# A change to a kernel

A Trainium2 kernel in raw Bass. Each change is traced through the code before it is run; then its result is given, and at the end why.

## The inputs

From the reference program:

~~~python
kernel_name = 'mk_gps_d1_gnn_r8_0a5db4'
~~~

The reference program's inputs, by name, type and shape:

~~~text
x: float32 [1250, 1024]
src: int32 [40000]
dst: int32 [40000]
L0_gnn_W_self0: float32 [1024, 1024]
L0_gnn_W_neigh0: float32 [1024, 1024]
L0_gnn_b0: float32 [1024]
L0_gnn_W_self1: float32 [1024, 1024]
L0_gnn_W_neigh1: float32 [1024, 1024]
L0_gnn_b1: float32 [1024]
L0_mix_Wq: float32 [1024, 1024]
L0_mix_Wk: float32 [1024, 1024]
L0_mix_Wv: float32 [1024, 1024]
L0_mix_proj: float32 [1024, 256]
L0_ffn_Wq: float32 [4, 1024, 1024]
L0_ffn_bq: float32 [4, 1024]
L0_ffn_Wk: float32 [4, 1024, 1024]
L0_ffn_bk: float32 [4, 1024]
L0_ffn_Wv: float32 [4, 1024, 1024]
L0_ffn_bv: float32 [4, 1024]
L0_ffn_Wg1: float32 [1024, 128]
L0_ffn_bg1: float32 [128]
L0_ffn_Wg2: float32 [128, 4]
L0_ffn_bg2: float32 [4]
L0_ffn_Wo: float32 [1024, 1024]
L0_ffn_bo: float32 [1024]
~~~

## The kernel

This version passes the check below. Parts that the changes do not touch are left out, as marked.

~~~python
import concourse.bass as bass
from concourse import mybir
from contextlib import ExitStack
class Count:
    def __init__(self):
        self.n, self.turn, self.per = 0, None, 0
    def add(self):
        self.n += 1
        return self.n if self.turn is None else self.turn * self.per + self.n
    def enter(self, turn, per):
        self.turn, self.per, self.start = turn, per, self.n
    def leave(self, turns):
        assert self.n - self.start == self.per, (self.n - self.start, self.per)
# ... lines 14 to 20 stand in the diff
    u32 = mybir.dt.uint32
    ALU, ACT, AX = mybir.AluOpType, mybir.ActivationFunctionType, mybir.AxisListType
    ds = bass.ds
    R, D = x.shape
    T = 125
    NT = R // T
    KB = D // 128
# ... lines 28 to 33 left out
    PB = PF_ // 128
    DW = 32
    NW = -(-R // DW)
    AW = NW * DW
    KW = NT * DW
    NE = fWq.shape[0]
    H, HD = 16, 64
    WQ = 256
    NQ = D // WQ
    CH = [(0, 418), (418, 416), (834, 416)]
    CM = CH[0][1]
# ... lines 45 to 55 left out
    SCH = [(0, 512), (512, 512), (1024, R - 1024)]
    SCALE = 0.125
    FAST_MAX = 4096.0
    assert R == NT * T and E == ET * T and ET == NG * GE and NW % 2 == 0
    ctx = ExitStack()
    with ctx:
        def sb(name, shape, dt=f32):
            return ctx.enter_context(nc.sbuf_tensor(name, shape, dt))
        def sem(name):
            return ctx.enter_context(nc.semaphore(name))
        ident = sb("ident", [128, 128])
# ... lines 67 to 73 stand in the diff
        st6 = sb("st6", [T, 2, 6])
        mv = sb("mv", [T, 8])
        stat = sb("stat", [T, NT, 2])
        zcol = sb("zcol", [T, 2])
        qkvb = sb("qkvb", [128, 3 * KB])
        pooled = sb("pooled", [128, NT, KB])
        pool8 = sb("pool8", [128, KB])
        gate = sb("gate", [1, 64])
        gidx = sb("gidx", [1, 8], u32)
        gidxf = sb("gidxf", [1, 8])
        hid = sb("hid", [128, 1])
        wsel = sb("wsel", [128, 2])
# ... lines 86 to 92 stand in the diff
        def at(name, shape, dt, offset):
            return nc.alloc_sbuf_tensor_at(name, shape, dt, offset=base_at + offset)
        XTh = at("XTh", [128, KB, R], f32r, 0)
        XTl = at("XTl", [128, KB, R], f32r, 40000)
        o = 80000
        Wst = at("Wst", [128, 2, KB // 2, WQ], f32, o)
        o += 8192
        Wh = [at(f"Wh{i}", [128, KB, WQ], f32r, o + 8192 * i) for i in range(2)]
        Wl = [at(f"Wl{i}", [128, KB, WQ], f32r, o + 16384 + 8192 * i) for i in range(2)]
        o += 32768
        G0 = o
# ... lines 104 to 106 left out
        iotw = at("iotw", [128, NW], f32, 18016)
        pcol = at("pcol", [128, 2], f32, 18176)
        gmm = at("gmm", [NG, 2], f32, 18208)
        cond = at("cond", [NG, 3, NW], f32, 18240)
        bnd = at("bnd", [NW, 2], f32, 18720)
        brow = at("brow", [1, 4, NW], f32, 18752)
        K0 = G0 + 77088
        slo = at("slo", [T, ET], f32, K0)
        key = at("key", [T, ET], f32, K0 + 1280)
        iot = at("iot", [128, KW], f16, K0 + 2560)
        tk = at("tk", [128, NW], f32, K0 + 3200)
        zw = at("zw", [T, 128], bf16, K0 + 3360)
        bint = at("bint", [1, 2, NW], i32, K0 + 3616)
# ... lines 120 to 126 stand in the diff
        Mkl = at("Mkl", [128, KB, PF_], f32r, G0 + 24576)
        L = G0 + 32768
        prh = at("prh", [128, KB, PF_], f32r, L)
        prl = at("prl", [128, KB, PF_], f32r, L + 8192)
        prf = at("prf", [128, KB, PF_], f32, L + 16384)
        xs = at("xs", [T, 2, D], f32, L + 24576)
        xn = at("xn", [T, 2, D], f32, L + 32768)
        xnh = [at(f"xnh{i}", [T, D], f32r, L + 4096 * i) for i in range(2)]
        xnl = [at(f"xnl{i}", [T, D], f32r, L + 8192 + 4096 * i) for i in range(2)]
        kph = at("kph", [T, 2, PF_], f32r, L + 16384)
        kpl = at("kpl", [T, 2, PF_], f32r, L + 18432)
        qph = at("qph", [128, PB, R], f32r, L)
        qpl = at("qpl", [128, PB, R], f32r, L + 10016)
# ... lines 140 to 143 left out
        kvh = at("kvh", [128, PB, D], f32r, G0 + 16384)
        kvl = at("kvl", [128, PB, D], f32r, G0 + 24576)
        xr = at("xr", [T, 2, D], f32, G0)
        bt2 = at("bt2", [T, 2, 512], f32, G0 + 8192)
        b1B = at("b1B", [T, D], f32, G0 + 12288)
# ... lines 149 to 170 stand in the diff
        KH = [at(f"KH{i}", [128, R], f32r, QK0[i]) for i in range(HB)]
        QS = [at(f"QS{i}", [128, R], f32r, QK0[i] + 5024) for i in range(HB)]
        KM = [at(f"KM{i}", [HD + 2, R], f32r, QK0[i] + 10048) for i in range(HB)]
        QM = [at(f"QM{i}", [HD + 2, R], f32r, QK0[i] + 15072) for i in range(HB)]
# ... lines 175 to 182 left out
        x2r = at("x2r", [T, 4, WQ], f32, V0)
        ot = at("ot", [T, 4, WQ], f32, V0 + 4096)
        boB = at("boB", [T, D], f32, V0 + 8192)
        ps = ctx.enter_context(nc.psum_tensor("ps", [128, 8 * 512], f32))
        def bank(i, p=128, n=512, c=0):
            return ps[0:p, 512 * i + c:512 * i + c + n]
        names = ["Mq", "Mk", "GT", "QP", "KV", "NUM", "Y0", "S0", "HT", "Y1", "S1", "X2", "Q", "K", "V", "O"]
        tiles = [KB, KB, 4, PB * 3, 4 * PB, 2 * NT, 4 * NT, 3 * KB, 3 * KB, 4 * NT, 4 * NT, 2 * NT, 3 * KB, 3 * KB,
                 4 * NT, 4 * NT]
        split = {"Mq", "Mk", "GT", "KV", "Y0", "Y1", "Q", "K", "V"}
        N, HI, STORED = {}, {}, {}
        n = h = 0
        st = 16
        for name, m in zip(names, tiles):
            N[name], HI[name], STORED[name] = n, h, st
            n += m
# ... lines 199 to 205 stand in the diff
        SIZE = dict(zip(names, tiles))
        def slot_free(ph, u, i):
            k = ORDER.index(ph)
            before = 0 if k == 0 else N[ORDER[k - 1]] + SIZE[ORDER[k - 1]] * (3 + u) // 4
# ... lines 210 to 213 left out
        WIN_Y0 = list(range(2, 2 * NT, 3))
        NS0 = NW // 2 - len(WIN_Y0)
        WIN_S0 = [list(range(j * NS0 // 12, (j + 1) * NS0 // 12)) for j in range(12)]
        assert len(WIN_Y0) % 2 == 0 and NS0 % 2 == 0
        WRDY = {k: 4 * i for i, k in enumerate(["Mq", "Mk", "Y0", "S0", "Y1", "S1", "Q", "K", "V", "O"])}
# ... lines 219 to 233 left out
        s_done = sem("s_done")
        s_st = [sem(f"s_st{k}") for k in range(4)]
        s_dve = sem("s_dve")
# ... lines 237 to 240 left out
        s_bnd = sem("s_bnd")
        s_oh = sem("s_oh")
        s_ohfree = sem("s_ohfree")
        s_win = sem("s_win")
# ... lines 245 to 250 stand in the diff
        s_x = [sem(f"s_x{k}") for k in range(2)]
        s_xn = sem("s_xn")
        s_xg = sem("s_xg")
        s_xh = sem("s_xh")
# ... lines 255 to 270 left out
        s_bt = [sem(f"s_bt{k}") for k in range(2)]
        s_b1 = sem("s_b1")
        s_y0 = [sem(f"s_y0{k}") for k in range(2)]
        s_s0 = [sem(f"s_s0{k}") for k in range(2)]
# ... lines 275 to 282 stand in the diff
        s_x2n = sem("s_x2n")
        s_pool = sem("s_pool")
        s_gmm = sem("s_gmm")
# ... lines 286 to 312 left out
        def _(sp):
            for k in range(4):
                sp.sem_inc(s_st[k], 16)
# ... lines 316 to 326 left out
            for t in range(NT + 1):
                if t < NT:
                    if t >= 2:
                        sp.wait_ge(s_done, 4 + N["NUM"] + 2 * (t - 1))
                    sp.dma_start(xr[:, t % 2, :], xt[t, :, :]).then_inc(s_xr[t % 2], 16)
                if t >= 1:
                    for c in range(2):
                        sp.wait_ge(s_done, 4 + N["NUM"] + 2 * (t - 1) + c + 1)
                        sp.dma_start(base[(t - 1) * T:t * T, 512 * c:512 * c + 512], bt2[:, c, :])\
                          .then_inc(s_bt[c], 16)
            def store_cols(ph, outs, tb, per_quarter_blocks=2):
                with sp.Fori(0, 2) as i:
                    for j in range(12):
                        u, b, c = j // 6, j // 3 % 2, j % 3
                        c0, cn = CH[c]
                        slot = (N[ph] + j) % 4
                        sp.wait_ge(s_done, i * 12 + (4 + N[ph] + j + 1))
                        for o_, t_ in zip(outs, tb):
                            dst_ = o_[ds(i * 512 + (2 * u + b) * 128, 128), c0:c0 + cn]
                            sp.dma_start(dst_, t_[:, slot, 0:cn]).then_inc(s_st[slot], 16)
            def store_rows(ph, outs, tb):
                with sp.Fori(0, 2) as i:
                    for j in range(2 * NT):
                        u, t = j // NT, j % NT
                        slot = (N[ph] + j) % 4
                        sp.wait_ge(s_done, i * (2 * NT) + (4 + N[ph] + j + 1))
                        for o_, t_ in zip(outs, tb):
                            sp.dma_start(o_[t * T:(t + 1) * T, ds(i * 512 + u * WQ, WQ)], t_[0:T, slot, 0:WQ])\
                              .then_inc(s_st[slot], 16)
            def stored(ph_next):
                for k in range(4):
                    sp.wait_ge(s_st[k], STORED[ph_next])
            store_rows("Y0", [y0hi, y0lo], y0t)
            store_cols("S0", [s0T], [s0t])
            sp.wait_ge(s_winev, 2 + NW)
            sp.dma_start(adj.rearrange("(b p) d -> p b d", p=T), adjr[:, :, :].bitcast(f32)).then_inc(s_adj, 16)
            stored("HT")
            y0v = [a.rearrange("(s p) c -> p s c", p=T) for a in (y0hi, y0lo)]
            for blk in range(KB):
# ... lines 366 to 370 left out
                for c, (c0, cn) in enumerate(CH):
                    m = 3 * blk + c
                    if m >= 2:
                        sp.wait_ge(s_zt, m - 1)
                    elif m == 0:
# ... lines 376 to 395 stand in the diff
                    if t >= 2:
                        sp.wait_ge(s_acc, N["X2"] + 2 * (t - 1))
                    sp.dma_start(adt[t % 2][:, :, :].bitcast(f32), adv[:, :, t * T:(t + 1) * T])\
                      .then_inc(s_at[t % 2], 16)
                    if t >= 2:
                        sp.wait_ge(s_done, 4 + N["X2"] + 2 * (t - 1))
                    sp.dma_start(b2[:, t % 2, :], base[t * T:(t + 1) * T, :]).then_inc(s_b2[t % 2], 16)
                if t >= 1:
                    sp.wait_ge(s_done, 4 + N["X2"] + 2 * t)
                    sp.dma_start(x2d[(t - 1) * T:t * T, :], x2s[:, (t - 1) % 2, :]).then_inc(s_x2[(t - 1) % 2], 16)
                if t == 0:
                    sp.dma_start(wg1[:, :, :], Wg1.rearrange("(k p) n -> p k n", p=128)).then_inc(s_gw, 16)
                    sp.dma_start(wg2[:, :], Wg2).then_inc(s_gw, 16)
                    sp.dma_start(bgr[:, 0:NE], bg2.rearrange("(a n) -> a n", a=1)).then_inc(s_gw, 16)
                    with nc.allow_non_contiguous_dma(reason="one small column layout"):
                        sp.dma_start(bg1c[:, :], bg1.rearrange("(p a) -> p a", a=1)).then_inc(s_gw, 16)
            sp.wait_ge(s_acc, N["Q"])
            for k_, b_ in enumerate((fbq, fbk, fbv)):
                sp.dma_start(b3[:, k_, :], b_).then_inc(s_eb, 16)
            store_cols("Q", [qhi, qlo], ot2)
            store_cols("K", [khi, klo], ot2)
            store_rows("V", [vhi, vlo], ot2)
            stored("V")
            def load_qk(h):
                k, rows = h % HB, slice(h * HD, (h + 1) * HD)
                for d_, a_ in ((KH[k][0:HD], khi), (KH[k][HD:128], khi), (QS[k][0:HD], qhi), (QS[k][HD:128], qlo),
                               (KM[k][0:HD], klo), (QM[k][0:HD], qhi)):
                    sp.dma_start(d_.bitcast(f32), a_[rows, :]).then_inc(s_qk[k], 16)
            def load_v(h):
                k, cols = h % 2, slice(h * HD, (h + 1) * HD)
# ... lines 426 to 442 left out
            sp.dma_start(boB[:, :], bo.partition_broadcast(T)).then_inc(s_bo, 16)
            store_rows("O", [out], [ot])
            for k in range(4):
                sp.wait_ge(s_st[k], ST_END)
            sp.wait_ge(s_x2[0], 16 * (NT // 2))
            sp.wait_ge(s_x2[1], 16 * (NT // 2))
        @block.gpsimd
        def _(g):
# ... lines 451 to 455 left out
            g.affine_select(out=ident[:, :], in_=ident[:, :], compare_op=ALU.not_equal, fill=1.0,
                            base=0, pattern=[[-1, 128]], channel_multiplier=1).then_inc(s_const, 1)
            imp = dict(allow_small_or_imprecise_dtypes=True)
            g.iota(iot[:, :], pattern=[[1, KW]], base=0, channel_multiplier=0, **imp).then_inc(s_const, 1)
            g.iota(tk[:, :], pattern=[[KW, NW]], base=0, channel_multiplier=0, **imp).then_inc(s_const, 1)
            g.iota(iotw[:, :], pattern=[[1, NW]], base=0, channel_multiplier=0, **imp).then_inc(s_const, 1)
            g.iota(iot4[:, :], pattern=[[1, NE]], base=0, channel_multiplier=0, **imp).then_inc(s_const, 1)
            g.iota(pcol[:, 0:1], pattern=[[0, 1]], base=NG, channel_multiplier=-1, **imp).then_inc(s_const, 1)
            g.iota(pcol[:, 1:2], pattern=[[0, 1]], base=1, channel_multiplier=1, **imp).then_inc(s_const, 1)
# ... lines 465 to 506 left out
            g.wait_ge(s_wready, 2 * WRDY["Y0"] + 2)
            for j in range(4):
                if j:
                    g.wait_ge(s_wt, 4 * j)
                g.dma_start(wst_rows, mWv[j * WQ:(j + 1) * WQ, :].rearrange("(e p) n -> p e n", p=128))\
                 .then_inc(s_wv, 16)
            g.wait_ge(s_wt, 16)
            quarters("Y0", W_neigh0, 8)
            quarters("S0", W_self0, 12)
            quarters("Y1", W_neigh1, 16)
            quarters("S1", W_self1, 20)
            g.wait_ge(s_gate, 1)
            e1 = g.value_load(gidx[0:1, 0:1], min_val=0, max_val=NE - 1)
            e2 = g.value_load(gidx[0:1, 1:2], min_val=0, max_val=NE - 1)
            def expert_load(q, kh):
                wv = (fWq, fWk, fWv)[q // 4].rearrange("e (k p) n -> p e k n", p=128)
                for a, e in enumerate((e1, e2)):
                    g.dma_start(wst2[:, kh, a, :, :], wv[:, ds(e, 1), 4 * kh:4 * kh + 4, q % 4 * WQ:(q % 4 + 1) * WQ]
# ... lines 525 to 530 stand in the diff
                    if kh == 0:
                        g.wait_ge(s_acc, slot_free("QKV"[q // 4], q % 2, q % 4 // 2))
                    gp[0] += 1
                    split_half(wst2[:, kh, 0, :, :], q % 2, kh, gp[0])
                    if q < 11:
                        g.wait_ge(s_wready, 2 * WRDY["Q"] + 2 + 2 * q + kh + 1)
                        expert_load(q + 1, kh)
            g.wait_ge(s_acc, N["O"])
            for k in range(4):
                g.wait_ge(s_st[k], STORED["O"])
# ... lines 541 to 547 left out
            def odd_lows(i, hh):
                for q in range(UN):
                    n = hh * UN + q
                    if q % 2:
                        cn = CH[q // NT][1]
# ... lines 553 to 563 left out
        def _(act):
            act.sem_inc(s_winev, 2)
            act.sem_inc(s_ex, 2)
            own = Count()
            def order(ins):
                ins.then_inc(s_act, 1)
                act.wait_ge(s_act, own.add())
            def highs(ph, loops, per, dst_of, bias_of=None, p=128, cols=None, slots=0, uses=0, after=None):
                with act.Fori(0, loops) as i:
                    for j in range(per):
                        slot = (N[ph] + j) % 4
                        n_ = cols(j)
                        wait_apart(act, s_acc, i * per + (N[ph] + j + 1))
                        if uses:
                            wait_apart(act, s_st[slot], i * (uses * per // 4) + (STORED[ph] + uses * (j // 4)))
                        b_ = bias_of(i, j) if bias_of else 0.0
                        act.activation(dst_of(i, j).bitcast(f32r) if uses else dst_of(i, j), bank(slot, p, n_),
                                       ACT.Identity if bias_of else ACT.Copy, bias=b_).then_inc(s_hi, 1)
                        if after:
                            after(i, j)
            def window_out(w, u):
                wait_apart(act, s_win, w + 1)
                act.copy(adjr[:, :, ds(w * DW, DW)].bitcast(f32),
                         bank(4 + u, T, KW).rearrange("p (b d) -> p b d", d=DW)).then_inc(s_winev, 1)
# ... lines 588 to 592 left out
            def feature_exp(m, p, n_):
                act.wait_ge(s_elm, m + 1)
                act.activation(elm[0:p, m % 2, 0:n_], elm[0:p, m % 2, 0:n_], ACT.Exp).then_inc(s_ele, 1)
# ... lines 596 to 634 left out
            for j in range(4):
# ... lines 636 to 641 left out
                for b in range(PB):
                    m = PB * j + b
                    act.wait_ge(s_acc, N["KV"] + m + 1)
                    act.copy(kvh[:, b, j * WQ:(j + 1) * WQ], bank((N["KV"] + m) % 4, 128, WQ)).then_inc(s_hi, 1)
            for k in range(2):
                act.wait_ge(s_bt[k], 16 * NT)
            def y0_windows(i, j):
                if j in WIN_Y0:
                    k = WIN_Y0.index(j)
                    window_out(act.snap(i * len(WIN_Y0) + k), k % 2)
            highs("Y0", 2, 2 * NT, lambda i, j: y0t[0][0:T, (N["Y0"] + j) % 4, 0:WQ], p=T, cols=lambda j: WQ, uses=32,
                  after=y0_windows)
            act.wait_ge(s_done, 4 + N["S0"])
            for k in range(4):
                act.wait_ge(s_st[k], STORED["S0"])
            with act.Fori(0, 2) as i:
                for j in range(12):
                    slot, cn = (N["S0"] + j) % 4, CH[j % 3][1]
                    wait_apart(act, s_acc, i * 12 + (N["S0"] + j + 1))
                    wait_apart(act, s_st[slot], i * 48 + (STORED["S0"] + 16 * (j // 4)))
                    act.copy(s0t[:, slot, 0:cn], bank(slot, 128, cn)).then_inc(s_done, 1)
                    for k in WIN_S0[j]:
                        window_out(act.snap(i * NS0 + (2 * len(WIN_Y0) + k)), k % 2)
            for m in range(3 * KB):
                c0, cn = CH[m % 3]
# ... lines 667 to 677 stand in the diff
                transposed_hi(slice(t * T, (t + 1) * T), lambda b: 2 * (NT + t) + b + 1)
            act.wait_ge(s_gmm, 1)
            act.wait_ge(s_gw, 16 * 4)
            act.activation(hid[:, :], bank(6, 128, 1), ACT.Relu, bias=bg1c[:, 0:1]).then_inc(s_ghid, 1)
            act.wait_ge(s_pool, 2)
            act.activation(gate[:, 33:34], gate[:, 32:33], ACT.Exp).then_inc(s_ghid, 1)
            for k in range(2):
                act.wait_ge(s_x2[k], 16 * (NT // 2))
            for a, ph in enumerate(("Q", "K")):
                highs(ph, 2, 12, lambda i, j: ot2[0][:, (N[ph] + j) % 4, 0:CH[j % 3][1]],
                      bias_of=lambda i, j: qkvb[:, ds(i * 4 + (KB * a + j // 3), 1)], cols=lambda j: CH[j % 3][1], uses=32)
            highs("V", 2, 2 * NT, lambda i, j: ot2[0][0:T, (N["V"] + j) % 4, 0:WQ], p=T, cols=lambda j: WQ, uses=32)
# ... lines 690 to 694 left out
            def output_hi(i, k):
                h, (c0, cn) = k // 3, CH[k % 3]
# ... lines 697 to 699 left out
                act.activation(XTh[rows, ds(blk, 1), c0:c0 + cn].rearrange("p a n -> p (a n)"), OB[k % 2][rows, 0:cn],
                               ACT.Identity, bias=qkvb[rows, ds(blk + 2 * KB, 1)]).then_inc(s_ao, 1)
            def heads(i, last):
# ... lines 703 to 729 left out
            with act.Fori(0, 2) as i:
                for j in range(2 * NT):
                    slot, u, t = (N["O"] + j) % 4, j // NT, j % NT
                    act.wait_ge(s_done, i * (2 * NT) + (N["O"] + j + 1))
                    act.dma_start(x2r[:, slot, :], x2d[t * T:(t + 1) * T, ds(i * 512 + u * WQ, WQ)])\
                       .then_inc(s_x2r[slot], 16)
        @block.vector
        def _(dve):
            v_ = nc.vector
            dve.sem_inc(s_done, 4)
            dve.sem_inc(s_el[0], 2)
            dve.sem_inc(s_ob, 2)
            own = Count()
            def order(ins):
                ins.then_inc(s_dve, 1)
                dve.wait_ge(s_dve, own.add())
# ... lines 746 to 752 left out
            v_.tensor_copy(sf, raw[:, 0, :]).then_inc(s_dve, 1); own.add()
            v_.tensor_copy(df, raw[:, 1, :]).then_inc(s_dve, 1); own.add()
# ... lines 755 to 759 left out
            v_.scalar_tensor_tensor(slf, bf_, -float(T), sf, ALU.mult, ALU.add).then_inc(s_idx, 1)
            order(v_.scalar_tensor_tensor(kf, bf_, float(DW), df, ALU.mult, ALU.add))
            v_.scalar_tensor_tensor(kf, hf, float(KW - DW), kf, ALU.mult, ALU.add).then_inc(s_idx, 1)
# ... lines 763 to 769 left out
            v_.tensor_copy(slo[:, :].rearrange("e (p g) -> e g p", g=GE),
                           bank(4, T, ET).rearrange("e (g p) -> e g p", g=GE)).then_inc(s_dve, 1); own.add()
            dve.wait_ge(s_idxT, 2)
            v_.tensor_copy(key[:, :].rearrange("e (p g) -> e g p", g=GE),
                           bank(5, T, ET).rearrange("e (g p) -> e g p", g=GE)).then_inc(s_dve, 1); own.add()
            dve.wait_ge(s_idxT, 3)
            v_.tensor_reduce(bnd[:, 0:1], bank(6, NW, NG), AX.X, ALU.max).then_inc(s_idx, 1)
            v_.tensor_reduce(bnd[:, 1:2], bank(6, NW, NG, NG), AX.X, ALU.max).then_inc(s_idx, 1)
# ... lines 778 to 783 left out
            v_.memset(degmax[:, :], 0.0).then_inc(s_bnd, 1)
# ... lines 785 to 787 left out
            def window_onehots(w):
                lo = dve.value_load(bint[0:1, 0, ds(w, 1)], min_val=0, max_val=NG - 1)
                cnt = dve.value_load(bint[0:1, 1, ds(w, 1)], min_val=1, max_val=NG)
                before = dve.snap(tot, min_val=0, max_val=NW * NG)
                dve.reg_mov(at_tile, lo * GE)
                tk_ = tk[0:T, ds(w, 1)]
                with dve.Fori(0, cnt) as k:
                    col = dve.snap(at_tile, min_val=0, max_val=ET - GE)
                    r = dve.snap(((before + k) & (RING // GE - 1)) * GE, min_val=0, max_val=RING - GE)
                    dve.wait_ge(s_ohfree, (before + k) + 1)
                    ohs_, ohk_ = ohs[:, ds(r, GE), :], ohk[:, ds(r, GE), :]
                    slo_, key_ = slo[:, ds(col, GE)], key[:, ds(col, GE)]
                    v_.tensor_tensor(ohs_, iot[0:T, 0:128].unsqueeze(1).to_broadcast([T, GE, 128]),
                                     slo_.unsqueeze(2).to_broadcast([T, GE, 128]), ALU.is_equal)
                    for m in range(GE):
                        ins = v_.tensor_scalar(ohk_[:, m, :], iot[0:T, :], tk_, key_[:, m:m + 1], ALU.add, ALU.is_equal)
                    ins.then_inc(s_oh, 1)
                    dve.reg_add(at_tile, at_tile, GE)
                dve.reg_add(tot, tot, cnt)
            def lows(ph, loops, per, hi_of, lo_of, bias_of=None, p=128, cols=None, before=None, own=None,
                     own_per=0):
                with dve.Fori(0, loops) as i:
                    if own:
                        own.enter(i, own_per)
                    for j in range(per):
                        if before:
                            before(i, j)
                        slot = (N[ph] + j) % 4
                        dve.wait_ge(s_hi, i * per + (HI[ph] + j + 1))
                        a = bank(slot, p, cols(j))
                        if bias_of:
                            ins = v_.scalar_tensor_tensor(lo_of(i, j), a, bias_of(i, j), hi_of(i, j), ALU.add, ALU.subtract)
                        else:
                            ins = v_.tensor_sub(lo_of(i, j), a, hi_of(i, j))
                        ins.then_inc(s_done, 1)
                if own:
                    own.leave(loops)
            def normalise(src_, dst_, done, keep=None):
                for c in range(2):
                    v_.bn_stats(st6[:, c, :], src_[:, 512 * c:512 * c + 512]).then_inc(s_dve, 1)
                    last = own.add()
                dve.wait_ge(s_dve, last)
# ... lines 830 to 841 left out
                if keep is not None:
                    v_.tensor_copy(stat[:, keep, 0:1], mv[:, 0:1]).then_inc(s_dve, 1); own.add()
                    v_.tensor_copy(stat[:, keep, 1:2], mv[:, 5:6]).then_inc(s_dve, 1); own.add()
                v_.tensor_scalar(dst_, src_, mv[:, 0:1], mv[:, 5:6], ALU.subtract, ALU.mult).then_inc(done, 1)
            def transposed_lo(t, m, sums=None):
                for b in range(2):
                    dve.wait_ge(s_Thi, m(b))
                    a = bank(4 + b, 128, 4 * T).rearrange("p (k n) -> p k n", n=T)
                    if sums is not None:
                        v_.tensor_reduce(pooled[:, sums, 4 * b:4 * b + 4], a, AX.X, ALU.add).then_inc(s_dve, 1)
# ... lines 852 to 854 left out
            def feature(m, a, p, n_, full, hi_, lo_):
                s = m % 2
                dve.wait_ge(*full)
                v_.tensor_scalar(elm[0:p, s, 0:n_], a, 0.0, None, ALU.min).then_inc(s_elm, 1)
# ... lines 859 to 862 left out
                v_.tensor_sub(lo_, elf[0:p, s, 0:n_], hi_.bitcast(f32)).then_inc(s_ell, 1)
# ... lines 864 to 872 left out
            for t in range(NT):
                if t + 1 < NT:
                    x_tile(t + 1)
                if t < 8:
                    for j in range(2 * t, 2 * t + 2):
                        mh, ml = ((Mqh, Mql), (Mkh, Mkl))[j // 8]
                        dve.wait_ge(s_hi, j + 1)
                        v_.tensor_sub(ml[:, j % 8, :], bank(j % 4, 128, PF_), mh[:, j % 8, :].bitcast(f32))\
                          .then_inc(s_done, 1)
# ... lines 882 to 894 left out
            for j in range(4):
                dve.wait_ge(s_hi, HI["GT"] + j + 1)
                v_.tensor_sub(flat(GTl[:, 2 * j:2 * j + 2, :]), bank(j), flat(GTh[:, 2 * j:2 * j + 2, :]).bitcast(f32))\
                  .then_inc(s_done, 1)
            for j in range(PB * 3):
# ... lines 900 to 903 left out
                dve.sem_inc(s_done, 1)
            for j in range(4):
# ... lines 906 to 909 left out
                for b in range(PB):
                    m = PB * j + b
                    dve.wait_ge(s_hi, HI["KV"] + m + 1)
                    v_.tensor_sub(kvl[:, b, j * WQ:(j + 1) * WQ], bank((N["KV"] + m) % 4, 128, WQ),
                                  kvh[:, b, j * WQ:(j + 1) * WQ].bitcast(f32)).then_inc(s_done, 1)
            dve.wait_ge(s_b1, 16)
            for t in range(NT):
# ... lines 917 to 919 left out
                order(v_.tensor_scalar(zcol[:, 0:1], bank(4 + t % 2, T, 1), 1e-8, None, ALU.add))
                order(v_.reciprocal(zcol[:, 1:2], zcol[:, 0:1]))
                for c in range(2):
# ... lines 923 to 926 left out
                    v_.scalar_tensor_tensor(bt2[:, c, :], bank(m % 4, T, 512), zcol[:, 1:2],
                                            xr[:, t % 2, 512 * c:512 * c + 512], ALU.mult, ALU.add).then_inc(s_done, 1)
            def y0_windows(i, j):
                if j + 2 in WIN_Y0:
                    window_onehots(dve.snap(i * len(WIN_Y0) + WIN_Y0.index(j + 2)))
# ... lines 932 to 953 stand in the diff
                order(v_.tensor_add(z, z, s0c[:, m % 2, 0:cn]))
# ... lines 955 to 969 stand in the diff
                    s = t % 2
                    dve.wait_ge(s_b2[s], 16 * (t // 2 + 1))
                    if t >= 2:
                        dve.wait_ge(s_x2[s], 16 * (t // 2))
                        dve.wait_ge(s_T, 2 * (NT + t - 1))
                    for c in range(2):
                        m = N["X2"] + 2 * t + c
                        dve.wait_ge(s_acc, m + 1)
                        v_.scalar_tensor_tensor(x2s[:, s, 512 * c:512 * c + 512], bank(m % 4, T, 512), deginv[:, t:t + 1],
                                                b2[:, s, 512 * c:512 * c + 512], ALU.mult, ALU.add).then_inc(s_done, 1)
                    dve.wait_ge(s_done, 4 + N["X2"] + 2 * t + 2)
                    normalise(x2s[:, s, :], x2n[:, s, :], s_x2n)
                if t >= 1:
                    transposed_lo(slice((t - 1) * T, t * T), lambda b: 2 * (NT + t - 1) + b + 1, sums=t - 1)
            dve.wait_ge(s_dve, own.n)
            order(v_.tensor_reduce(pool8[:, :], pooled[:, :, :].rearrange("p t k -> p k t"), AX.X, ALU.add))
            v_.tensor_scalar(pool8[:, :], pool8[:, :], 1.0 / R, None, ALU.mult).then_inc(s_pool, 1)
# ... lines 987 to 989 left out
            order(v_.tensor_add(gate[:, 0:NE], bank(7, 1, NE), bgr[:, 0:NE]))
# ... lines 991 to 995 left out
            order(v_.tensor_scalar(gate[:, 34:35], gate[:, 33:34], 1.0, None, ALU.add))
            order(v_.reciprocal(gate[:, 40:41], gate[:, 34:35]))
# ... lines 998 to 1007 left out
            def combine(q4, kh, q):
# ... lines 1009 to 1011 left out
                v_.scalar_tensor_tensor(sa, sb_, wsel[:, 1:2], sa, ALU.mult, ALU.add).then_inc(s_comb, 1)
# ... lines 1013 to 1023 left out
            for q in range(4):
                for t in range(NT):
# ... lines 1026 to 1028 left out
                    slot = (N["V"] + j) % 4
                    dve.wait_ge(s_hi, HI["V"] + j + 1)
                    v_.tensor_sub(ot2[1][0:T, slot, 0:WQ].bitcast(f32r), bank(slot, T, WQ), ot2[0][0:T, slot, 0:WQ])\
                      .then_inc(s_done, 1)
# ... lines 1033 to 1053 left out
            def output_lo(i, k):
# ... lines 1055 to 1058 left out
                v_.scalar_tensor_tensor(XTl[rows, ds(blk, 1), c0:c0 + cn].rearrange("p a n -> p (a n)"),
                                        OB[k % 2][rows, 0:cn], qkvb[rows, ds(blk + 2 * KB, 1)],
                                        XTh[rows, ds(blk, 1), c0:c0 + cn].rearrange("p a n -> p (a n)").bitcast(f32),
                                        ALU.add, ALU.subtract).then_inc(s_aol, 1)
# ... lines 1063 to 1090 left out
            with dve.Fori(0, 2) as i:
                own.enter(i, 2 * NT)
                for j in range(2 * NT):
                    slot, u, t = (N["O"] + j) % 4, j // NT, j % NT
                    dve.wait_ge(s_acc, i * (2 * NT) + (N["O"] + j + 1))
                    dve.wait_ge(s_x2r[slot], i * 80 + 16 * (j // 4 + 1))
                    dve.wait_ge(s_st[slot], i * 80 + (STORED["O"] + 16 * (j // 4)))
                    order(v_.tensor_add(ot[:, slot, :], bank(slot, T, WQ), x2r[:, slot, :]))
                    v_.tensor_add(ot[:, slot, :], ot[:, slot, :], boB[:, ds(i * 512 + u * WQ, WQ)]).then_inc(s_done, 1)
            own.leave(2)
        @block.tensor
        def _(pe):
# ... lines 1103 to 1112 left out
            def weights_stationary(ph, bh, bl, chunks, after=None):
                per = 4 * len(chunks)
                with pe.Fori(0, 2) as i:
                    for u in range(2):
                        wait_weights(i, ph, u)
                        for b in range(2):
                            for c, (c0, cn) in enumerate(chunks):
                                j = (2 * u + b) * len(chunks) + c
                                slot = (N[ph] + j) % 4
                                pe.wait_ge(s_done, i * per + (N[ph] + j + 1))
# ... lines 1123 to 1129 left out
            def weights_moving(ph, ah, al, rows, count, after=None):
                per = 2 * count
                with pe.Fori(0, 2) as i:
                    for u in range(2):
                        wait_weights(i, ph, u)
                        for t in range(count):
                            j = u * count + t
                            slot = (N[ph] + j) % 4
                            pe.wait_ge(s_done, i * per + (N[ph] + j + 1))
# ... lines 1139 to 1160 left out
            def window(w, u):
                cnt = pe.value_load(bint[0:1, 1, ds(w, 1)], min_val=1, max_val=NG)
                before = pe.snap(tot, min_val=0, max_val=NW * NG)
                pe.wait_ge(s_winev, w + 1)
# ... lines 1165 to 1183 left out
            for t in range(NT):
                if t < 8:
                    pe.wait_ge(s_wready, 2 * (t + 1) + 2)
                    for b in range(2):
                        j = 2 * t + b
                        pe.wait_ge(s_done, j + 1)
# ... lines 1190 to 1198 left out
            pe.wait_ge(s_done, 4 + N["GT"])
# ... lines 1200 to 1227 left out
            for j in range(PB * 3):
                n_ = N["QP"] + j
                c0, cn = CH[j % 3]
                pb = j // 3
                pe.wait_ge(s_done, n_ + 1)
# ... lines 1233 to 1240 left out
            for j in range(4):
# ... lines 1242 to 1251 left out
                for b in range(PB):
                    n_ = N["KV"] + PB * j + b
                    pe.wait_ge(s_done, n_ + 1)
                    for k in range(KB):
                        ins = three(bank(n_ % 4, 128, WQ), GTh[:, k, b * 128:(b + 1) * 128],
# ... lines 1257 to 1260 left out
            pe.wait_ge(s_done, 4 + N["NUM"])
            for t in range(NT):
                rows = slice(t * T, (t + 1) * T)
                if t >= 2:
                    pe.wait_ge(s_done, 4 + N["NUM"] + 2 * (t - 2) + 1)
# ... lines 1266 to 1269 left out
                for c in range(2):
                    n_ = N["NUM"] + 2 * t + c
                    pe.wait_ge(s_done, n_ + 1)
                    for b in range(PB):
                        ins = three(bank(n_ % 4, T, 512), qph[:, b, rows], qpl[:, b, rows],
# ... lines 1275 to 1277 left out
            def y0_windows(i, j):
                if j in WIN_Y0:
                    k = WIN_Y0.index(j)
                    window(pe.snap(i * len(WIN_Y0) + k), k % 2)
            weights_moving("Y0", XTh, XTl, T, NT, after=y0_windows)
            def s0_windows(i, j):
# ... lines 1284 to 1294 stand in the diff
                for s_i in range(n_s):
                    yh, yl, ad = ys[s_i]
                    for part, y_ in enumerate((yh, yl)):
                        y_, ad_ = (y_, ad) if exact_first else (y_.bitcast(f32), ad.bitcast(f32))
# ... lines 1299 to 1301 left out
            def aggregate_cols(fast):
                for blk in range(KB):
                    for c, (c0, cn) in enumerate(CH):
# ... lines 1305 to 1307 left out
                        pe.wait_ge(s_done, N["HT"] + m + 1)
                        ins = counts_product(bank((N["HT"] + m) % 4, 128, cn),
                                             [(y0sh[blk % 2][:, s, :], y0sl[blk % 2][:, s, :], adjr[:, s, c0:c0 + cn])
# ... lines 1311 to 1313 left out
                aggregate_cols(True)
            with pe.Else():
                aggregate_cols(False)
# ... lines 1317 to 1324 stand in the diff
                        pe.wait_ge(s_at[t % 2], 16 * (t // 2 + 1))
                        for c in range(2):
                            n_ = N["X2"] + 2 * t + c
                            cols = slice(512 * c, 512 * c + 512)
                            pe.wait_ge(s_done, n_ + 1)
                            ins = counts_product(bank(n_ % 4, T, 512),
                                                 [(y1h[:, s, cols], y1l[:, s, cols], adt[t % 2][:, s, :])
                                                  for s in range(NT)], False, fast)
                            ins.then_inc(s_acc, 1)
                    if t:
# ... lines 1335 to 1337 left out
                        transposes(x2n[:, (t - 1) % 2, :], s_T)
# ... lines 1339 to 1344 left out
            for k in range(KB):
                ins = mm(bank(6, 128, 1), wg1[:, k, :], pool8[:, k:k + 1], start=k == 0, stop=k == KB - 1)
            ins.then_inc(s_gmm, 1)
            pe.wait_ge(s_ghid, 1)
            mm(bank(7, 1, NE), hid[:, :], wg2[:, :], start=True, stop=True).then_inc(s_gmm, 1)
            pe.wait_ge(s_pool, 3)
            mm(bank(6, NE, 128), gate[:, 52:56], ones[0:1, :], start=True, stop=True)
# ... lines 1352 to 1411 left out
            def heads(i, last):
                for n in range(HB * UN + LAG):
                    h, q = n // UN, n % UN
                    ahead = not (last and h == HB - 1) and n < HB * UN
# ... lines 1416 to 1419 left out
                    if n >= LAG:
                        values(i, n - LAG, last)
                    if q in ROWS_AT and ahead:
                        maxima_row(i, (h + 1) * NT + ROWS_AT.index(q))
            pe.wait_ge(s_done, 4 + N["O"])
# ... lines 1425 to 1435 left out
_INS = ['x', 'src', 'dst', 'L0_gnn_W_self0', 'L0_gnn_W_neigh0', 'L0_gnn_b0', 'L0_gnn_W_self1', 'L0_gnn_W_neigh1',
        'L0_gnn_b1', 'L0_mix_Wq', 'L0_mix_Wk', 'L0_mix_Wv', 'L0_mix_proj', 'L0_ffn_Wq', 'L0_ffn_bq', 'L0_ffn_Wk',
        'L0_ffn_bk', 'L0_ffn_Wv', 'L0_ffn_bv', 'L0_ffn_Wg1', 'L0_ffn_bg1', 'L0_ffn_Wg2', 'L0_ffn_bg2', 'L0_ffn_Wo',
# ... lines 1439 to 1445 stand in the diff
    import numpy as _np
    import concourse.bacc as _bacc
    from concourse import mybir as _mybir
    from concourse.bass_utils import run_bass_kernel_spmd as _run
# ... lines 1450 to 1464 left out
~~~

## The check

Each version is built for the chip and then run in the instruction-level simulator with its race detector on. The run must end, and the outputs must be finite and agree with the reference within bounds. A version can fail by a data race, a semaphore race, a deadlock, NaN or inf, wrong values, a read of memory that it has not written, or a refusal by the build. The simulator fills memory that was never written with NaN and refuses most reads of bytes that still belong to an earlier tile.

## Change 1, to the kernel above

~~~diff
--- before.py
+++ after.py
@@ -14,7 +14,7 @@
         self.turn, self.n = None, self.start + self.per * turns
 def gps_layer_kernel(nc, x, src, dst, W_self0, W_neigh0, b0, W_self1, W_neigh1, b1,
                      mWq, mWk, mWv, proj, fWq, fbq, fWk, fbk, fWv, fbv, Wg1, bg1, Wg2, bg2,
-                     Wo, bo, out, adj, base, y0hi, y0lo, s0T, y1hi, y1lo, x2d, qhi, qlo, khi, klo, vhi, vlo,
+                     Wo, bo, out, adj, base, y0hi, y0lo, s0T, x2d, qhi, qlo, khi, klo, vhi, vlo,
                      degrow):
     f32, f32r = mybir.dt.float32, mybir.dt.float32r
     bf16, f16, i32 = mybir.dt.bfloat16, mybir.dt.float16, mybir.dt.int32
@@ -67,7 +67,6 @@
         ones = sb("ones", [128, 128])
         onesr = sb("onesr", [128, 2], f32r)
         b0c = sb("b0c", [128, KB])
-        deginvB = sb("deginvB", [128, R])
         deginv = sb("deginv", [T, NT])
         degmax = sb("degmax", [1, 2])
         slow = sb("slow", [1, 1], i32)
@@ -86,7 +85,7 @@
         w4 = sb("w4", [NE, 128])
         iot4 = sb("iot4", [1, NE])
         att_m = sb("att_m", [T, 2])
-        ARENA = 203136
+        ARENA = 208160
         base_at = nc.sbuf_base
         base_at += -base_at % 32
         arena = sb("arena", [128, ARENA // 4])
@@ -120,7 +119,7 @@
         adjr = at("adjr", [T, NT, AW], f32r, G0)
         ohs = at("ohs", [T, RING, 128], bf16, G0 + 61984)
         ohk = at("ohk", [T, RING, KW], bf16, G0 + 61984 + 256 * RING)
-        degp = at("degp", [T, R], f32, G0 + 71744)
+        degp = at("degp", [T, R], f32, 203136)
         Mqh = at("Mqh", [128, KB, PF_], f32r, G0)
         Mql = at("Mql", [128, KB, PF_], f32r, G0 + 8192)
         Mkh = at("Mkh", [128, KB, PF_], f32r, G0 + 16384)
@@ -149,22 +148,23 @@
         y0t = [at(f"y0t{c}", [T, 4, WQ], f32, G0 + 51200 + 4096 * c) for c in range(2)]
         s0t = at("s0t", [128, 4, CM], f32, G0 + 51200)
         ot2 = [at(f"ot2{c}", [128, 4, CM], f32, G0 + 16384 + 6720 * c) for c in range(2)]
-        bs = at("bs", [T, 4, WQ], f32, G0 + 30720)
         y0sh = [at(f"y0sh{i}", [T, NT, 128], f32r, G0 + 51200 + 10240 * i) for i in range(2)]
         y0sl = [at(f"y0sl{i}", [T, NT, 128], f32r, G0 + 56320 + 10240 * i) for i in range(2)]
         s0c = at("s0c", [128, 2, CM], f32, G0 + 71744)
         zt = at("zt", [128, 2, CM], f32, G0 + 75104)
-        y1l = at("y1l", [T, NT, D], f32r, 80000)
-        adt = [at(f"adt{i}", [T, NT, T], f32r, G0 + 5024 * i) for i in range(2)]
-        b2 = at("b2", [T, 2, D], f32, G0 + 10048)
-        x2s = at("x2s", [T, 2, D], f32, G0 + 18240)
-        x2n = at("x2n", [T, 2, D], f32, G0 + 26432)
+        deginvB = at("deginvB", [128, R], f32, 203136)
+        y1l = at("y1l", [T, NT, D], f32r, G0)
+        bs = at("bs", [T, 4, WQ], f32, 203136)
+        adt = [at(f"adt{i}", [T, NT, T], f32r, 80000 + 5024 * i) for i in range(2)]
+        b2 = at("b2", [T, 2, D], f32, 80000 + 10048)
+        x2s = at("x2s", [T, 2, D], f32, 80000 + 18240)
+        x2n = at("x2n", [T, 2, D], f32, 80000 + 26432)
         V0 = G0 + 40960
         y1h = at("y1h", [T, NT, D], f32r, V0)
-        wg1 = at("wg1", [128, KB, 128], f32, G0 + 34816)
-        wg2 = at("wg2", [128, NE], f32, G0 + 38912)
-        bgr = at("bgr", [1, 8], f32, G0 + 38944)
-        bg1c = at("bg1c", [128, 1], f32, G0 + 38976)
+        wg1 = at("wg1", [128, KB, 128], f32, 80000 + 34624)
+        wg2 = at("wg2", [128, NE], f32, 80000 + 38720)
+        bgr = at("bgr", [1, 8], f32, 80000 + 38752)
+        bg1c = at("bg1c", [128, 1], f32, 80000 + 38784)
         wst2 = at("wst2", [128, 2, 2, KB // 2, WQ], f32, G0)
         b3 = at("b3", [NE, 3, D], f32, V0)
         QK0 = [80000, 80000 + 20096, G0, G0 + 20096]
@@ -199,7 +199,7 @@
             h += m if name in split else 0
             if name in ("S0", "S1", "O"):
                 st += 16 * (m // 4)
-            if name in ("Y0", "Y1", "Q", "K", "V"):
+            if name in ("Y0", "Q", "K", "V"):
                 st += 32 * (m // 4)
         END, ST_END = n, st
         ORDER = ["Mq", "Mk", "KV", "Y0", "S0", "Y1", "S1", "Q", "K", "V", "O"]
@@ -245,6 +245,7 @@
         s_winev = sem("s_winev")
         s_degp = sem("s_degp")
         s_deg = sem("s_deg")
+        s_slow = sem("s_slow")
         s_dinv = sem("s_dinv")
         s_adj = sem("s_adj")
         s_row = sem("s_row")
@@ -275,8 +276,6 @@
         s_zt = sem("s_zt")
         s_hh = sem("s_hh")
         s_bs = [sem(f"s_bs{k}") for k in range(4)]
-        s_y1h = sem("s_y1h")
-        s_y1l = sem("s_y1l")
         s_at = [sem(f"s_at{k}") for k in range(2)]
         s_b2 = [sem(f"s_b2{k}") for k in range(2)]
         s_x2 = [sem(f"s_x2{k}") for k in range(2)]
@@ -376,20 +375,15 @@
                         sp.wait_ge(s_deg, len(CH))
                     sp.dma_start(s0c[:, m % 2, 0:cn], s0T[blk * 128:(blk + 1) * 128, c0:c0 + cn])\
                       .then_inc(s_s0[m % 2], 16)
-            sp.wait_ge(s_dinv, 1)
+            sp.wait_ge(s_dinv, 3)
             sp.dma_start(degrow.rearrange("(a n) -> a n", a=1), deginvB[0:1, :]).then_inc(s_row, 16)
             sp.wait_ge(s_row, 16)
             with nc.allow_non_contiguous_dma(reason="one small column layout"):
                 sp.dma_start(deginv[:, :], degrow.rearrange("(t p) -> p t", p=T)).then_inc(s_row, 16)
-            store_rows("Y1", [y1hi, y1lo], ot2)
-            stored("S1")
-            y1v = [a.rearrange("(s p) c -> p s c", p=T) for a in (y1hi, y1lo)]
-            sp.dma_start(y1h[:, :, :].bitcast(f32), y1v[0]).then_inc(s_y1h, 16)
-            store_rows("S1", [base], [ot2[0]])
+            store_rows("S1", [base], [bs])
             stored("X2")
             sp.wait_ge(s_acc, N["X2"])
             sp.wait_ge(s_adj, 16)
-            sp.dma_start(y1l[:, :, :].bitcast(f32), y1v[1]).then_inc(s_y1l, 16)
             adv = adj.rearrange("(b p) d -> p b d", p=T)
             for t in range(NT + 1):
                 if t < NT:
@@ -525,6 +519,8 @@
                                 .rearrange("p e k n -> p (e k) n")).then_inc(s_we[kh], 16)
             for kh in range(2):
                 expert_load(0, kh)
+            for k in range(2):
+                g.wait_ge(s_x2[k], 16 * (NT // 2))
             for q in range(12):
                 for kh in range(2):
                     g.wait_ge(s_comb, 2 * q + kh + 1)
@@ -667,11 +663,12 @@
                 act.wait_ge(s_zt, m + 1)
                 act.copy(XTh[:, m // 3, c0:c0 + cn], zt[:, m % 2, 0:cn]).then_inc(s_hh, 1)
             act.wait_ge(s_adj, 16)
-            highs("Y1", 2, 2 * NT, lambda i, j: ot2[0][0:T, (N["Y1"] + j) % 4, 0:WQ], p=T, cols=lambda j: WQ, uses=32)
+            highs("Y1", 2, 2 * NT, lambda i, j: y1h[:, j % NT, ds(i * 512 + j // NT * WQ, WQ)], p=T, cols=lambda j: WQ)
+            act.wait_ge(s_row, 32)
             with act.Fori(0, 2) as i:
                 for j in range(2 * NT):
                     slot, u, t = (N["S1"] + j) % 4, j // NT, j % NT
-                    act.wait_ge(s_done, i * (2 * NT) + (N["S1"] + j + 1))
+                    act.wait_ge(s_st[slot], i * 80 + (STORED["S1"] + 16 * (j // 4)))
                     act.dma_start(bs[:, slot, :], base[t * T:(t + 1) * T, ds(i * 512 + u * WQ, WQ)])\
                        .then_inc(s_bs[slot], 16)
             for t in range(NT):
@@ -932,22 +929,35 @@
             lows("Y0", 2, 2 * NT, lambda i, j: y0t[0][0:T, (N["Y0"] + j) % 4, 0:WQ],
                  lambda i, j: y0t[1][0:T, (N["Y0"] + j) % 4, 0:WQ].bitcast(f32r), p=T, cols=lambda j: WQ,
                  before=y0_windows)
+            def column_sums(c0, n_):
+                v_.tensor_reduce(degp[:, ds(c0, n_)], adjr[:, :, ds(c0, n_)].bitcast(f32).rearrange("p b d -> p d b"),
+                                 AX.X, ALU.add).then_inc(s_degp, 1)
+            dve.wait_ge(s_winev, 2 + 2 * len(WIN_Y0) - 1)
+            column_sums(0, DW * (2 * len(WIN_Y0) - 1))
             with dve.Fori(0, 2) as i:
                 for k in range(NS0):
-                    window_onehots(dve.snap(i * NS0 + (2 * len(WIN_Y0) + k)))
+                    w = dve.snap(i * NS0 + (2 * len(WIN_Y0) + k))
+                    window_onehots(w)
+                    dve.wait_ge(s_winev, i * NS0 + (2 + 2 * len(WIN_Y0) + k))
+                    column_sums(dve.snap(i * (NS0 * DW) + (2 * len(WIN_Y0) + k - 1) * DW), DW)
             dve.wait_ge(s_winev, 2 + NW)
-            v_.tensor_reduce(degp[:, :], adjr[:, :, 0:R].bitcast(f32).rearrange("p b d -> p d b"), AX.X, ALU.add)\
-              .then_inc(s_degp, 1)
+            column_sums((NW - 1) * DW, R - (NW - 1) * DW)
             for c, (c0, cn) in enumerate(CH):
                 dve.wait_ge(s_deg, c + 1)
-                order(v_.tensor_scalar(deginvB[:, c0:c0 + cn], bank((6, 7, 4)[c], 128, cn), 1.0, None, ALU.max))
-            order(v_.reciprocal(deginvB[:, :], deginvB[:, :]))
-            order(v_.tensor_reduce(degmax[:, 0:1], deginvB[0:1, :], AX.X, ALU.min))
-            order(v_.tensor_scalar(degmax[:, 1:2], degmax[:, 0:1], 1.0 / FAST_MAX, None, ALU.is_lt))
-            v_.tensor_copy(slow[:, :], degmax[:, 1:2]).then_inc(s_dinv, 1)
+                v_.tensor_scalar(deginvB[:, c0:c0 + cn], bank((6, 7, 4)[c], 128, cn), 1.0, None, ALU.max)\
+                  .then_inc(s_dve, 1)
+                last = own.add()
+            dve.wait_ge(s_dve, last)
+            order(v_.tensor_reduce(degmax[:, 0:1], deginvB[0:1, :], AX.X, ALU.max))
+            order(v_.tensor_scalar(degmax[:, 1:2], degmax[:, 0:1], FAST_MAX, None, ALU.is_gt))
+            v_.tensor_copy(slow[:, :], degmax[:, 1:2]).then_inc(s_slow, 1)
+            for c0, cn in CH:
+                v_.reciprocal(deginvB[:, c0:c0 + cn], deginvB[:, c0:c0 + cn]).then_inc(s_dinv, 1)
             for m in range(3 * KB):
                 c0, cn = CH[m % 3]
                 z = zt[:, m % 2, 0:cn]
+                if m < 3:
+                    dve.wait_ge(s_dinv, m + 1)
                 dve.wait_ge(s_acc, N["HT"] + m + 1)
                 order(v_.tensor_mul(z, bank((N["HT"] + m) % 4, 128, cn), deginvB[:, c0:c0 + cn]))
                 dve.wait_ge(s_s0[m % 2], 16 * (m // 2 + 1))
@@ -955,15 +965,14 @@
                 v_.tensor_scalar(z, z, b0c[:, m // 3:m // 3 + 1], 0.0, ALU.add, ALU.max).then_inc(s_zt, 1)
                 dve.wait_ge(s_hh, m + 1)
                 v_.tensor_sub(XTl[:, m // 3, c0:c0 + cn], z, XTh[:, m // 3, c0:c0 + cn].bitcast(f32)).then_inc(s_done, 1)
-            lows("Y1", 2, 2 * NT, lambda i, j: ot2[0][0:T, (N["Y1"] + j) % 4, 0:WQ],
-                 lambda i, j: ot2[1][0:T, (N["Y1"] + j) % 4, 0:WQ].bitcast(f32r), p=T, cols=lambda j: WQ)
+            lows("Y1", 2, 2 * NT, lambda i, j: y1h[:, j % NT, ds(i * 512 + j // NT * WQ, WQ)].bitcast(f32),
+                 lambda i, j: y1l[:, j % NT, ds(i * 512 + j // NT * WQ, WQ)], p=T, cols=lambda j: WQ)
             with dve.Fori(0, 2) as i:
                 for j in range(2 * NT):
                     slot = (N["S1"] + j) % 4
                     dve.wait_ge(s_acc, i * (2 * NT) + (N["S1"] + j + 1))
                     dve.wait_ge(s_bs[slot], i * 80 + 16 * (j // 4 + 1))
-                    dve.wait_ge(s_st[slot], i * 80 + (STORED["S1"] + 16 * (j // 4)))
-                    v_.tensor_add(ot2[0][0:T, slot, 0:WQ], bank(slot, T, WQ), bs[:, slot, :]).then_inc(s_done, 1)
+                    v_.tensor_add(bs[:, slot, :], bank(slot, T, WQ), bs[:, slot, :]).then_inc(s_done, 1)
             dve.wait_ge(s_row, 32)
             for t in range(NT + 1):
                 if t < NT:
@@ -1284,11 +1293,11 @@
                 for k in WIN_S0[j]:
                     window(pe.snap(i * NS0 + (2 * len(WIN_Y0) + k)), k % 2)
             weights_stationary("S0", XTh, XTl, CH, after=s0_windows)
-            pe.wait_ge(s_degp, 1)
+            pe.wait_ge(s_degp, 2 + 2 * NS0)
             for c, (c0, cn) in enumerate(CH):
                 mm(bank((6, 7, 4)[c], 128, cn), ones[0:T, :], degp[:, c0:c0 + cn], start=True, stop=True)\
                     .then_inc(s_deg, 1)
-            pe.wait_ge(s_dinv, 1)
+            pe.wait_ge(s_slow, 1)
             slow_ = pe.value_load(slow[0:1, 0:1], min_val=0, max_val=1)
             def counts_product(dst_, ys, a, exact_first):
                 n_s = len(ys)
@@ -1317,8 +1326,7 @@
             pe.wait_ge(s_done, 4 + N["Y1"])
             weights_moving("Y1", XTh, XTl, T, NT)
             weights_moving("S1", XTh, XTl, T, NT)
-            pe.wait_ge(s_y1h, 16)
-            pe.wait_ge(s_y1l, 16)
+            pe.wait_ge(s_done, 4 + N["S1"])
             def aggregate_rows(fast):
                 for t in range(NT + 1):
                     if t < NT:
@@ -1439,7 +1447,7 @@
         'L0_ffn_bo']
 _OUTS = [((1250, 1024), 'float32')]
 _SCRATCH = [("adj", (1250, 1280)), ("base", (1250, 1024)), ("y0hi", (1250, 1024)), ("y0lo", (1250, 1024)),
-            ("s0T", (1024, 1250)), ("y1hi", (1250, 1024)), ("y1lo", (1250, 1024)), ("x2d", (1250, 1024)),
+            ("s0T", (1024, 1250)), ("x2d", (1250, 1024)),
             ("qhi", (1024, 1250)), ("qlo", (1024, 1250)), ("khi", (1024, 1250)), ("klo", (1024, 1250)), ("vhi", (1250, 1024)), ("vlo", (1250, 1024)),
             ("degrow", (1250,))]
 def kernel(**inputs):
~~~

### Trace

1. The hunks in diff order:
   - The signature drops `y1hi, y1lo`.
   - `deginvB` leaves `sb`. `ARENA` goes from 203136 to 208160.
   - `degp` moves to 203136. `bs` moves there too, and `deginvB` is placed there.
   - `y1l` moves to G0. `adt`, `b2`, `x2s`, `x2n`, `wg1`, `wg2`, `bgr` and `bg1c` move to 80000 and up.
   - `STORED` no longer counts Y1.
   - `s_slow` is new; `s_y1h` and `s_y1l` are gone.
   - sp: `s_dinv` target 3, no Y1 stores or reloads, S1 stored from `bs`.
   - gpsimd: new waits on `s_x2`.
   - ACT: Y1 highs go into `y1h`, then a wait on `s_row` 32, and the `bs` loads are guarded by `s_st`.
   - DVE: partial `column_sums`, `s_slow` before three reciprocals, Y1 lows into `y1l`, S1 added in place in `bs`.
   - PE: `s_degp` target 2 + 2*NS0, `s_slow`, and `s_done` before X2.
   - `_SCRATCH` drops two names.

2. Space. `deginvB` took 1250*4 = 5000 bytes, 5024 when rounded to 32. The arena grows by 5024, so the total changes by 0 to 24 bytes. Inside it, 203136 + 5000 = 208136 <= 208160, and `bs` ends at 203136 + 4096 = 207232. G0 = 80000 + 8192 + 32768 = 120960. `y1l` takes 10*1024*4 = 40960, so it ends exactly at V0. `y1h` ends at G0 + 81920 = 202880, below 203136. In the 80000 block: `adt` to +10048, `b2` to +18240, `x2s` to +26432, `x2n` to +34624, `wg1` to +38720, `wg2` 16 bytes to +38736, `bgr` +38752 to +38784, `bg1c` to +38788, all below +40960. No overlap within a phase.

3. Window arithmetic. NW = 40 and WIN_Y0 = 2,5,8,11,14,17, so 12 windows fall in Y0. NS0 = 20 - 6 = 14. `s_winev` starts at 2.
   - The first sum waits for 13, so windows 0..10 are out. It covers columns 0..351 = 11*32.
   - i=0,k=0: wait 14, windows 0..11 out, sum at 352 (window 11).
   - i=0,k=13: wait 27, windows 0..24 out, sum at 24*32 = 768.
   - i=1,k=0: wait 28, windows 0..25 out, sum at 448 + 352 = 800 (window 25).
   - i=1,k=13: wait 41, windows 0..38 out, sum at 1216 (window 38).
   - The tail waits for 42 and sums 2 columns at 1248.
   
   All 1250 columns are covered once. `s_degp` reaches 1 + 28 + 1 = 30, and PE waits for 2 + 28 = 30.

4. Can the new DVE wait in S0 deadlock? DVE makes the one-hots of w, then waits for window w-1 to be evacuated. That needs PE's `window(w-1)`, whose one-hots are already issued, and ACT's `window_out`. ACT in S0 waits on `s_acc` and `s_st`, besides `s_win` in `window_out`, and increments `s_done` itself, so nothing there needs DVE work later than the one-hots already issued. PE's window wants `s_winev >= w + 1`, that is w-1 windows out, again older work. Window 11 leaves at Y0 i=1, j=17, whose one-hots come at j=15. No cycle.

5. Does `column_sums` race with ACT's writes into `adjr`? The sum reads only evacuated windows' columns, and ACT writes later windows' columns. The bytes are disjoint. The operand is [125, 32, 10] reduced on its last axis into [125, 32], both in SBUF, with offsets formed as in the existing dynamic slices.

6. `degp` and `deginvB` share bytes. PE matmul c reads `degp[:, c0:c0+cn]` and increments `s_deg`. DVE writes chunk c of `deginvB` only after `dve.wait_ge(s_deg, c + 1)`. Chunks are 0..417, 418..833 and 834..1249, so a write to chunk 0 misses matmul 1's read. The three writes are closed by `dve.wait_ge(s_dve, last)` before the row is reduced.

7. The slow flag: before, min(1/d) < 1/4096; now max(d) > 4096. Same decision. PE waits for `s_slow` 1 before `value_load`. Reciprocals overwrite the row only after the ordered reduce. `s_dinv` reaches 3; DVE waits 1, 2, 3 at m = 0, 1, 2, and later m are covered by m = 2. sp waits for 3 before it reads the row. Bank 4 for the third degree product is free, since `s_degp` 30 lies behind `s_winev` 42.

8. First writes of `y1h` (G0+40960..81920) and `y1l` (G0..40960). Tenants are `adjr` (to G0+51200), `y0sh`/`y0sl`, `s0c`, `zt` and the window tables. ACT waits for `s_adj` 16, closing the DMA read of `adjr`. It also waits for `s_acc` N["Y1"]+1. PE issues that product after HT and after `s_done` 4+N["Y1"], which follows DVE's last `tensor_sub` on `zt`. DVE's lows follow `s_hi`. Nothing of the old tenants is open.

9. Values of Y1: tile j holds rows of t = j % 10 and columns i*512 + (j//10)*256. The former DRAM route "(s p) c -> p s c" gives the same place. Output stays f32r for high and low. With `uses` 0 no `s_st` is awaited, right for a destination written once. PE's `s_done` 4+N["S1"] means all 40 lows are done, and each low followed its high.

10. `bs` over `deginvB`: who still reads `deginvB`? DVE's HT products ended before Y1 by step 8. sp's copy to `degrow` ended before `s_row` 32, since sp waits for 16 between its two DMAs. ACT's `wait_ge(s_row, 32)` closes it. sp reaches those DMAs after `s_zt` 22, so the wait is met.

11. The S1 ring: N["Y0"] = 54, yet any four successive j cover all slots. 20 tiles per turn give 5 stores per slot, 80 per turn. STORED["S1"] now equals the value after S0. ACT waits i*80 + STORED["S1"] + 16*(j//4), the store of the slot's previous use; the load raises `s_bs`, DVE waits for it, adds in place and raises `s_done`; sp then stores. For j=4 this needs only the store of j=0; for i=1, j=0 it is +80, the fifth store. The next store of a slot cannot be in flight during that wait. `base` is written only after its block was read. STORED["X2"] adds 160, matching 10 stores per slot.

12. The moved X2 buffers replace the weights at 80000. sp loads `adt`, `b2` and `wg1` after `s_acc` N["X2"], when S1's products have finished reading Wh/Wl and the splits of Wst lie behind them. DVE writes `x2s` after `s_b2` and `s_acc`.

13. Leaving X2: could the expert weights in Wh/Wl overwrite `x2s` while it is still being stored? gpsimd now waits for `s_x2` 80 on both, equal to 5 stores each. `x2n`, `adt`, `b2` and `wg1` are consumed before `s_gate`. `wst2` on `y1l`'s bytes is loaded after `s_gate`, so after all of X2's products. `ot2` is written after `s_acc` N["Q"]+1. The body of `split_half` is left out; the printed calls sit after the wait.

14. The parameter list and `_SCRATCH` lose the same two names in the same position.

15. No fault was found. The riskiest new access is the `bs` load over `deginvB`, closed by `act.wait_ge(s_row, 32)` together with `pe.wait_ge(s_done, 4 + N["Y1"])`. The expert weights over `x2s` come next, closed by the new `s_x2` waits. The forecast is a pass.

Verdict before the run: it passes the check (chance of passing: 85 in 100).

### Result

The version passed the check.

## Why change 1 passed

A near version failed with a data race:

~~~text
RaceCondition: Single-core race (core 0)
WRITE(ohk_73) without proper synchronization with prior op WRITE(degp_74) which is DVE instruction #739, but this WRITE is only synchronized with DVE instructions through #734.
Prior Instruction I-8270 : DVE TensorReduce wait:S[s_winev]>=13 out=[dt.float32@degp_74_set:[[1250, 125], [1, 352]]] in=[dt.float32@adjr_71_set:[[12800, 125], [1, 352], [1280, 10]]] op=AluOpType.add axis=AxisListType.X  update:S[s_degp]++1
[cut]
~~~

From that version to this one:

~~~diff
--- before.py
+++ after.py
@@ -120,5 +120,5 @@
         ohs = at("ohs", [T, RING, 128], bf16, G0 + 61984)
         ohk = at("ohk", [T, RING, KW], bf16, G0 + 61984 + 256 * RING)
-        degp = at("degp", [T, R], f32, G0 + 71744)
+        degp = at("degp", [T, R], f32, 203136)
         Mqh = at("Mqh", [128, KB, PF_], f32r, G0)
         Mql = at("Mql", [128, KB, PF_], f32r, G0 + 8192)
@@ -665,4 +665,5 @@
             act.wait_ge(s_adj, 16)
             highs("Y1", 2, 2 * NT, lambda i, j: y1h[:, j % NT, ds(i * 512 + j // NT * WQ, WQ)], p=T, cols=lambda j: WQ)
+            act.wait_ge(s_row, 32)
             with act.Fori(0, 2) as i:
                 for j in range(2 * NT):
~~~

The easiest place to break was `degp`. The old kernel reduced once, after `dve.wait_ge(s_winev, 2 + NW)`, when every window had been evacuated, so `degp` could share bytes with the `ohs`/`ohk` ring. Change 1 starts `column_sums` while later windows still write one-hots. What keeps it right is `degp = at("degp", [T, R], f32, 203136)`: bytes 203136 to 208136, above `bint` and inside the 208160-byte arena.

The near version kept `G0 + 71744`. Its message names the first sum (`S[s_winev]>=13`, out `[1, 352]`) and a later `WRITE(ohk_73)`, synchronized only through DVE #734, not #739. The ring starts at G0 + 61984 and takes 896 bytes per slot. `RING` is not printed, but the reported conflict needs at least 11 slots; the `RING // GE - 1` mask makes 16 likely, ending at G0 + 76320. A semaphore wait alone would not have saved that version, because later one-hots would overwrite sums already made (not run). The rule comes from the code: a result that is kept needs bytes which no later loop trip writes.

The other differing line, `act.wait_ge(s_row, 32)`, orders the `bs` loads after the `degrow` read of `deginvB`. The near message does not show what its absence does (not run).

On a chip. No chip run of this version is shown, and a pass in the simulator leaves that open.

The trace in hindsight. The forecast was right. Steps 2 and 5 came closest to the deciding point, but neither compares `degp` with `ohs`/`ohk`. Step 2 says only "No overlap within a phase", and step 5 checks `adjr` alone. Step 6 takes up `degp` against `deginvB`, and step 15 ranks `bs` over `deginvB` as riskiest, so the near version's fault is never named. Step 10 does find the purpose of the other differing line.

Recounted and sound: 12 windows in Y0, NS0 = 14, sums at columns 352 to 1216, a 2-column tail, `s_degp` 30, and 160 more in `STORED["X2"]`. Step 13 leaves the `split_half` body unseen. The pass settles for the checker the open doubts over the early sums, the in-place `bs` ring and the X2 move.

To carry over. When one late reduction is split into pieces that run inside a producer loop, compare the result buffer's bytes with every buffer the remaining trips still write, besides the reduction's input. A shared address that was safe after the loop may no longer be.
